# A change to a kernel

A Trainium2 kernel in Tile for eight cores. Each change is traced through the code before it is run; then its result is given, and at the end why.

## The inputs

From the reference program:

~~~python
kernel_name = 'mk_cond_seq_d2_seqx_r8_71e28d'
~~~

The reference program's inputs, by name, type and shape, before any split over the cores:

~~~text
x: bfloat16 [4, 256, 256]
cond_2048: bfloat16 [4, 256]
mask_1x1xSxS_ff0: bfloat16 [1, 1, 256, 256]
L0_cond_W_ada: bfloat16 [512, 256]
L0_cond_b_ada: bfloat16 [512]
L0_cond_Wq: bfloat16 [256, 256]
L0_cond_Wkd: bfloat16 [64, 256]
L0_cond_Wku: bfloat16 [64, 64]
L0_cond_Wvu: bfloat16 [64, 64]
L0_cond_Wo: bfloat16 [256, 256]
L1_cond_Wqkv: bfloat16 [768, 256]
L1_cond_q_bias: bfloat16 [256]
L1_cond_v_bias: bfloat16 [256]
L1_cond_scale_mul_log: bfloat16 [1, 16, 1, 1]
L1_cond_Wproj: bfloat16 [256, 256]
L1_cond_bproj: bfloat16 [256]
L1_cond_Wada: bfloat16 [1536, 256]
L1_cond_bada: bfloat16 [1536]
L1_cond_Wfc1: bfloat16 [1024, 256]
L1_cond_bfc1: bfloat16 [1024]
L1_cond_Wfc2: bfloat16 [256, 1024]
L1_cond_bfc2: bfloat16 [256]
~~~

## The kernel

This version passes the check below.

~~~python
import numpy as np
import ml_dtypes
from concourse import bass, mybir
from concourse.libnrt import (
    PhysicalAddress,
    get_dma_mask_from_physical,
    logical_to_physical_core_id,
)
F32 = mybir.dt.float32
BF = mybir.dt.bfloat16
H16 = mybir.dt.float16
ACT = mybir.ActivationFunctionType
ALU = mybir.AluOpType
AX = mybir.AxisListType
NEG = -1.0e30
PAIR = ("core_a", "core_b")
def input_shard_spec():
    return {
        "x": (PAIR, None, None),
        "cond_2048": (PAIR, None),
        "mask_1x1xSxS_ff0": (None, None, "hbm", None),
        "L0_cond_Wq": ("hbm", None),
        "L0_cond_Wku": ("hbm", None),
        "L0_cond_Wvu": ("hbm", None),
    }
def _consts():
    bf = ml_dtypes.bfloat16
    idx = np.arange(256)
    blk = idx // 128
    masked = ((np.abs(idx[None] - idx[:, None]) > 32) & ~((idx % 64 == 0)[None])) | (
        blk[None] > blk[:, None]
    )
    m = np.where(masked, NEG, 0.0).astype(np.float32)
    eye = np.eye(128, dtype=np.float32)
    r16 = np.zeros((16, 16), np.float32)
    for d in range(8):
        r16[d + 8, d] = -1.0
        r16[d, d + 8] = 1.0
    rot = np.kron(np.eye(8, dtype=np.float32), r16)
    m0 = m[0:128, 0:128]
    m1 = m[128:256, :]
    m1s = np.concatenate([m1[:, 96:256], m1[:, [0, 64]]], axis=1)
    ex = np.zeros((32, 288), np.float32)
    for j in range(4):
        for e in range(2):
            g = j // 2
            c = 32 * j + 16 * e
            ex[16 * g : 16 * g + 16, c : c + 16] = 0.25 * np.eye(16)
            ex[16 * g : 16 * g + 16, 128 + c : 128 + c + 16] = 0.25 * r16
    ex[:, 256:288] = np.eye(32)
    exp = np.zeros((128, 288), np.float32)
    exp[:32] = ex
    on = np.zeros((128, 64), np.float32)
    on[:, 0:16] = 1.0
    on[:, 48:64] = 1.0
    bo = np.kron(np.eye(8, dtype=np.float32), np.ones((16, 16), np.float32))
    even = ((np.arange(128) // 16) % 2 == 0).astype(np.float32)
    cb = np.concatenate([eye, rot, exp, on, bo, m0, m1s, m1], axis=1).astype(bf)
    freqs = 1.0 / 10000.0 ** (np.arange(0, 16, 2) / 16.0)
    ang = idx[:, None] * freqs[None, :]
    p = np.arange(128) % 8
    cos = np.cos(ang)[:, p].T
    sin = np.sin(ang)[:, p].T
    ch = np.concatenate([cos, sin, even[:, None], 1.0 - even[:, None]], axis=1).astype(np.float16)
    return cb, ch
def kernel(tc, ins, outs):
    nc = tc.nc
    cb_np, ch_np = _consts()
    cb_d = nc.inline_tensor(cb_np, name="cst_bf")
    ch_d = nc.inline_tensor(ch_np, name="cst_h")
    V, S, P, T = nc.vector, nc.scalar, nc.gpsimd, nc.tensor
    ET = mybir.EngineType
    POOL = [ET.Pool]
    ordered = {ET.PE, ET.Activation, ET.DVE, ET.Pool, ET.SP}
    with tc.sbuf_pool(name="sb", bufs=1) as sb, tc.psum_pool(name="ps", bufs=1) as ps, tc.manual_schedule(engines=ordered):
        def t(name, shape, dt):
            return sb.tile(shape, dt, name=name)
        def bank(i, name):
            return ps.tile([128, 512], F32, tag="b%d" % i, name=name)
        def bc(ap, n):
            return ap.unsqueeze(1).broadcast_to([ap.shape[0], n, ap.shape[1]])
        def mm(out, lhsT, rhs, start, stop):
            T.matmul(out, lhsT=lhsT, rhs=rhs, start=start, stop=stop, skip_group_check=True)
        S.preload_act_table_set("natural_log_exp_and_others")
        brow = t("brow", [1, 4096], BF)
        offs, pos = {}, 0
        def row(q, name):
            nonlocal pos
            n = ins[name].shape[0]
            q.dma_start(out=brow[:, pos : pos + n], in_=ins[name][:].unsqueeze(0))
            offs[name] = pos
            pos += n
        def br(name, lo, n):
            return brow[:, offs[name] + lo : offs[name] + lo + n]
        def wT(name, src, rows, cols):
            w = t(name, [128, cols // 128, rows], BF)
            nc.sync.dma_start_transpose(out=w[:], in_=src)
            return w
        CB, C0 = cb_np.shape[1], 736
        x = t("x", [128, 2, 256], BF)
        cb = t("cb", [128, CB], BF)
        wkv = t("wkv", [32, 2, 64], BF)
        wq = t("wq", [128, 256], BF)
        wkd = t("wkd", [64, 256], BF)
        cond = t("cond", [128, 2], BF)
        ch = t("ch", [128, 514], H16)
        nc.sync.dma_start(out=x[:], in_=ins["x"][0].rearrange("(t p) c -> p t c", p=128))
        nc.scalar.dma_start(out=cb[:, 0:C0], in_=cb_d[:, 0:C0])
        nc.gpsimd.dma_start(out=cond[:], in_=ins["cond_2048"][0].rearrange("(k p) -> p k", p=128))
        nc.gpsimd.dma_start(out=wkv[:, 0, :], in_=ins["L0_cond_Wku"][:, :])
        nc.gpsimd.dma_start(out=wkv[:, 1, :], in_=ins["L0_cond_Wvu"][:, :])
        wadaT0 = wT("wadaT0", ins["L0_cond_W_ada"][:, :], 512, 256)
        nc.scalar.dma_start(out=wkd[:], in_=ins["L0_cond_Wkd"][:, :])
        nc.scalar.dma_start(out=wq[:], in_=ins["L0_cond_Wq"][:, :])
        row(nc.sync, "L0_cond_b_ada")
        nc.gpsimd.dma_start(out=ch[:], in_=ch_d[:, :])
        nc.gpsimd.dma_start(out=cb[:, C0:CB], in_=cb_d[:, C0:CB])
        wadaT = wT("wadaT", ins["L1_cond_Wada"][:, :], 1536, 256)
        wqkvT = wT("wqkvT", ins["L1_cond_Wqkv"][:, :], 768, 256)
        wsqT = t("wsqT", [128, 2, 2, 256], BF)
        woT, wprojT = wsqT[:, 0, :, :], wsqT[:, 1, :, :]
        wfc1T = wT("wfc1T", ins["L1_cond_Wfc1"][:, :], 1024, 256)
        wfc2T = wT("wfc2T", ins["L1_cond_Wfc2"][:, :], 256, 1024)
        for n in ("q_bias", "v_bias", "bfc1"):
            row(nc.sync, "L1_cond_" + n)
        row(nc.gpsimd, "L1_cond_bada")
        sml = t("sml", [128, 2], BF)
        for k in range(2):
            nc.gpsimd.dma_start(
                out=sml[:, k : k + 1],
                in_=ins["L1_cond_scale_mul_log"][0, 8 * k : 8 * k + 8, 0, :].broadcast_to([8, 16]),
            )
        wsq = t("wsq", [128, 2, 2, 256], BF)
        for n, name in enumerate(("L0_cond_Wo", "L1_cond_Wproj")):
            nc.gpsimd.dma_start(out=wsq[:, n, :, :], in_=ins[name].rearrange("(b p) c -> p b c", p=128))
        pid = nc.gpsimd.partition_id()
        half = pid % 2
        xo = t("xo", [128, 256], BF)
        nc.gpsimd.dma_start(out=xo[:], in_=ins["x"][0][bass.ds(half * 128, 128), :])
        amask = t("amask", [128, 256], BF)
        msrc = ins["mask_1x1xSxS_ff0"][0, 0]
        nc.gpsimd.dma_start(out=amask[:, 0:128], in_=msrc[:, bass.ds(half * 128, 128)])
        nc.gpsimd.dma_start(out=amask[:, 128:256], in_=msrc[:, bass.ds(128 - half * 128, 128)])
        for n in ("bproj", "bfc2"):
            row(nc.gpsimd, "L1_cond_" + n)
        o = 0
        def take(w):
            nonlocal o
            r = cb[:, o : o + w]
            o += w
            return r
        eyerot = cb[:, 0:256]
        eye = take(128)
        take(128)
        ex = take(288)
        ones = take(64)
        bones = take(128)
        m0 = take(128)
        m1s = take(162)
        m1 = take(256)
        cos, sin = ch[:, 0:256], ch[:, 256:512]
        zz = t("zz", [128, 512], BF)
        V.memset(zz[:], 0.0)
        epsc = t("epsc", [128, 2], F32)
        V.memset(epsc[:, 0:1], 1e-5)
        V.memset(epsc[:, 1:2], 1e-6)
        l20 = t("l20", [128, 1], F32)
        V.memset(l20[:], float(10.0 * np.log(2.0)))
        add0 = t("add0", [128, 4], F32)
        V.memset(add0[:, 0:2], 1.0)
        V.memset(add0[:, 2:4], 0.0)
        add1 = t("add1", [128, 8], F32)
        V.memset(add1[:, 0:4], 1.0)
        V.memset(add1[:, 4:8], 0.0)
        lneps = t("lneps", [128, 1], F32)
        V.memset(lneps[:], 1e-24)
        onr = t("onr", [1, 128], BF)
        V.memset(onr[:], 1.0)
        vp = t("vp", [128, 2, 2, 2, 32], BF)
        V.memset(vp[:], 0.0)
        vall = t("vall", [128, 2, 512], BF)
        V.memset(vall[:, 0, :], 0.0)
        kall = t("kall", [128, 2, 256], BF)
        ybuf = t("ybuf", [128, 2, 128], BF)
        gbuf = t("gbuf", [128, 8, 256], BF)
        P.memset(gbuf[:], 0.0)
        def fill(b, n):
            for _ in range(n):
                mm(b[:], zz[:, 0:128], zz[:], True, True)
        def warm(i, n, tag):
            fill(bank(i, "warm" + tag), n)
        warm(7, 8, "a")
        def stats(xin, n, eps_i, tag):
            st = t("st" + tag, [128, n, 6], F32)
            mv = t("mv" + tag, [128, n, 2], F32)
            rs = t("rs" + tag, [128, n], F32)
            for i in range(n):
                V.bn_stats(out=st[:, i, :], in_=xin(i))
            for i in range(n):
                V.bn_aggr(out=mv[:, i, :], in_=st[:, i, :])
            S.activation(out=rs[:], in_=mv[:, :, 1], func=ACT.Ln, bias=epsc[:, eps_i : eps_i + 1])
            S.activation(out=rs[:], in_=rs[:], func=ACT.Exp, scale=-0.5)
            return mv, rs
        xn = t("xn", [128, 2, 256], H16)
        eyeh = t("eyeh", [128, 128], H16)
        mv0, rs0 = stats(lambda i: x[:, i, :], 2, 0, "a")
        V.tensor_copy(out=eyeh[:], in_=eye)
        for i in range(2):
            V.tensor_scalar(out=xn[:, i, :], in0=x[:, i, :], scalar1=mv0[:, i, 0:1], scalar2=rs0[:, i : i + 1], op0=ALU.subtract, op1=ALU.mult)
        pa = bank(3, "pa")
        for i in range(4):
            for k in range(2):
                mm(pa[:, i : i + 1], wadaT0[:, k, 128 * i : 128 * i + 128], cond[:, k : k + 1], i + k == 0, False)
        pw = bank(6, "pw")
        mm(pw[0:64, 0:256], wkv[:, 0, :], ex[0:32, 0:256], True, True)
        mm(pw[0:64, 256:288], wkv[:, 1, :], ex[0:32, 256:288], True, True)
        wkvT = t("wkvT", [64, 288], BF)
        S.copy(out=wkvT[:], in_=pw[0:64, 0:288])
        wqT = t("wqT", [128, 2, 256], BF)
        wkvE = t("wkvE", [128, 2, 288], H16)
        hT = t("hT", [128, 2, 256], H16)
        phs, pks = [], []
        for k in range(2):
            ph = bank(k, "ph%d" % k)
            for i in range(2):
                mm(ph[:, 128 * i : 128 * i + 128], xn[:, i, 128 * k : 128 * k + 128], eyeh[:], True, True)
            phs.append(ph)
        for i in range(4):
            mm(pa[:, i : i + 1], br("L0_cond_b_ada", 128 * i, 128), onr[:, 0:1], False, True)
        for k in range(2):
            pk = bank((4, 2)[k], "pk%d" % k)
            mm(pk[:, 0:288], wkd[:, 128 * k : 128 * k + 128], wkvT[:], True, True)
            pks.append(pk)
        pqs = [bank((5, 6)[k], "pq%d" % k) for k in range(2)]
        for k in range(2):
            mm(pqs[k][:, 0:256], wq[:, 128 * k : 128 * k + 128], eyerot, True, True)
        mod0 = t("mod0", [128, 4], F32)
        V.tensor_tensor(out=mod0[:], in0=pa[:, 0:4], in1=add0[:], op=ALU.add)
        S.activation(out=hT[:, 0, :], in_=phs[0][:, 0:256], func=ACT.Identity, bias=mod0[:, 2:3], scale=mod0[:, 0:1])
        V.tensor_scalar(out=hT[:, 1, :], in0=phs[1][:, 0:256], scalar1=mod0[:, 1:2], scalar2=mod0[:, 3:4], op0=ALU.mult, op1=ALU.add)
        S.copy(out=wkvE[:, 0, :], in_=pks[0][:, 0:288])
        V.tensor_copy(out=wkvE[:, 1, :], in_=pks[1][:, 0:288])
        S.copy(out=wqT[:, 0, :], in_=pqs[0][:, 0:256])
        V.tensor_copy(out=wqT[:, 1, :], in_=pqs[1][:, 0:256])
        warm(7, 2, "a2")
        kb, rkb, qb_, rqb = bank(7, "kb"), bank(4, "rkb"), bank(5, "qb_"), bank(2, "rqb")
        for dst, w, off in ((rkb, wkvE, 128), (kb, wkvE, 0), (rqb, wqT, 128), (qb_, wqT, 0)):
            for k in range(2):
                mm(dst[:, 0:256], w[:, k, off : off + 128], hT[:, k, :], k == 0, k == 1)
        pv = bank(1, "pv")
        for i in range(2):
            for k in range(2):
                mm(pv[:, 32 * i : 32 * i + 32], hT[:, k, 128 * i : 128 * i + 128], wkvE[:, k, 256:288], k == 0, k == 1)
        sB = [bank((0, 3, 6, 4)[j], "sB%d" % j) for j in range(4)]
        for j in range(4):
            mm(sB[j][:, 0:324], eye, bc(m1s, 2), True, False)
        cf = t("cf", [128, 2], F32)
        V.tensor_copy(out=cf[:], in_=ch[:, 512:514])
        qk = t("qk", [128, 2, 256], H16)
        rqk = t("rqk", [128, 2, 256], H16)
        t1 = t("t1", [128, 2, 256], H16)
        t2 = t("t2", [128, 2, 256], H16)
        qe = t("qe", [128, 2, 2, 128], H16)
        S.copy(out=rqk[:, 1, :], in_=rkb[:, 0:256])
        S.copy(out=rqk[:, 0, :], in_=rqb[:, 0:256])
        V.tensor_tensor(out=t1[:, 1, :], in0=kb[:, 0:256], in1=cos, op=ALU.mult)
        V.tensor_tensor(out=t2[:, 1, :], in0=rqk[:, 1, :], in1=sin, op=ALU.mult)
        V.tensor_tensor(out=t1[:, 0, :], in0=qb_[:, 0:256], in1=cos, op=ALU.mult)
        V.tensor_tensor(out=qk[:, 1, :], in0=t1[:, 1, :], in1=t2[:, 1, :], op=ALU.add)
        V.tensor_tensor(out=t2[:, 0, :], in0=rqk[:, 0, :], in1=sin, op=ALU.mult)
        V.tensor_tensor(out=qk[:, 0, :], in0=t1[:, 0, :], in1=t2[:, 0, :], op=ALU.add)
        qsrc = qk[:, 0, :].rearrange("p (t q) -> p t q", t=2)
        V.tensor_scalar(out=qe[:, :, 0, :], in0=qsrc, scalar1=cf[:, 0:1], scalar2=None, op0=ALU.mult)
        pvr = pv[:, 0:64].rearrange("p (t g d) -> p t g d", t=2, g=2)
        for e in range(2):
            S.copy(out=vp[:, :, :, e, 16 * e : 16 * e + 16], in_=pvr)
        S.activation(out=qe[:, :, 1, :], in_=qsrc, func=ACT.Identity, scale=cf[:, 1:2])
        sl = t("sl", [128, 2], F32)
        S.activation(out=sl[:], in_=cond[:], func=ACT.Exp, scale=-1.0)
        V.tensor_scalar(out=sl[:], in0=sl[:], scalar1=1.0, scalar2=None, op0=ALU.add)
        V.reciprocal(out=sl[:], in_=sl[:])
        slb = t("slb", [128, 2], BF)
        V.tensor_tensor(out=slb[:], in0=cond[:], in1=sl[:], op=ALU.mult)
        sA = [bank((2, 1)[n], "sA%d" % n) for n in range(2)]
        tB, tA = {}, {}
        def mask_tB(j, bi):
            b = tB[j] = bank(bi, "tB%d" % j)
            for k in range(2):
                mm(b[:, 256 * k : 256 * k + 256], m1[:, 128 * k : 128 * k + 128], bc(eye, 2), k == 0, False)
        for n in range(2):
            for h in range(2):
                mm(sA[n][:, 256 * h : 256 * h + 256], eye, bc(m0, 2), h == 0, False)
        mask_tB(0, 7)
        mask_tB(1, 5)
        def qk_sA(js):
            for e in range(2):
                for j in js:
                    r = slice(32 * j, 32 * j + 32)
                    c = 256 * (j // 2) + 128 * e
                    mm(sA[j % 2][:, c : c + 128], qe[r, 0, e, :], qk[r, 1, 0:128], False, True)
        def qk_tB(js):
            for k in range(2):
                for j in js:
                    r = slice(32 * j, 32 * j + 32)
                    mm(tB[j][:, 256 * k : 256 * k + 256], qk[r, 1, 128 * k : 128 * k + 128], qe[r, 1, :, :], False, False)
        for e in range(2):
            for j in range(4):
                r = slice(32 * j, 32 * j + 32)
                mm(sB[j][:, 162 * e : 162 * e + 160], qe[r, 1, e, :], qk[r, 1, 96:256], False, True)
            for j in range(4):
                r = slice(32 * j, 32 * j + 32)
                mm(sB[j][:, 162 * e + 160 : 162 * e + 162], qe[r, 1, e, :], qk[r, 1, 0:128:64], False, True)
        qk_sA((0, 1))
        qk_tB((0, 1))
        nm = t("nm", [128, 2, 4, 2], BF)
        def max_sB(j):
            V.tensor_reduce(out=nm[:, 1, j, :], in_=sB[j][:, 0:324].rearrange("p (e k) -> p e k", e=2), axis=AX.X, op=ALU.max, negate=True)
        def max_sA(j):
            c = 256 * (j // 2)
            V.tensor_reduce(out=nm[:, 0, j, :], in_=sA[j % 2][:, c : c + 256].rearrange("p (e k) -> p e k", e=2), axis=AX.X, op=ALU.max, negate=True)
        max_sB(0)
        max_sB(1)
        max_sA(0)
        max_sA(1)
        max_sB(2)
        max_sB(3)
        pA = t("pA", [128, 4, 256], BF)
        pB = t("pB", [128, 4, 512], BF)
        def max_tB(j):
            tv = tB[j][:].rearrange("p (k e q) -> p k e q", k=2, e=2)
            for e in range(2):
                mm(tv[:, :, e, :], nm[:, 1, j, e : e + 1].broadcast_to([128, 128]), bc(eye, 2), False, True)
            S.activation(out=pB[:, j, :], in_=tB[j][:], func=ACT.Exp)
        max_tB(0)
        mask_tB(2, 0)
        max_tB(1)
        mask_tB(3, 3)
        qk_tB((2, 3))
        qk_sA((2, 3))
        max_sA(2)
        max_sA(3)
        max_tB(2)
        max_tB(3)
        for j in range(4):
            tA[j] = bank((6, 4, 7, 5)[j], "tA%d" % j)
            mm(tA[j][:, 0:256], m0, bc(eye, 2), True, False)
        for j in range(4):
            r = slice(32 * j, 32 * j + 32)
            mm(tA[j][:, 0:256], qk[r, 1, 0:128], qe[r, 0, :, :], False, False)
        for j in range(4):
            for e in range(2):
                mm(tA[j][:, 128 * e : 128 * e + 128], nm[:, 0, j, e : e + 1].broadcast_to([128, 128]), eye, False, True)
            S.activation(out=pA[:, j, :], in_=tA[j][:, 0:256], func=ACT.Exp)
        def normalise(dst, py, psm, rc):
            S.activation(out=rc, in_=psm, func=ACT.Ln)
            S.activation(out=rc, in_=rc, func=ACT.Exp, scale=-1.0)
            V.tensor_tensor(out=dst, in0=py, in1=rc, op=ALU.mult)
        yT = t("yT", [128, 256], BF)
        rc0 = t("rc0", [128, 256], F32)
        pyB, psB = bank(2, "pyB"), bank(1, "psB")
        for dst, wsel in ((psB, lambda k, j, e: ones[:, 32 * e : 32 * e + 32]), (pyB, lambda k, j, e: vp[:, k, j // 2, e, :])):
            for k in range(2):
                for e in range(2):
                    for j in range(4):
                        mm(dst[32 * j : 32 * j + 32, 0:128], wsel(k, j, e), pB[:, j, 256 * k + 128 * e : 256 * k + 128 * e + 128], k + e == 0, k + e == 2)
        normalise(yT[:, 128:256], pyB[:, 0:128], psB[:, 0:128], rc0[:, 128:256])
        pyA, psA = bank(0, "pyA"), bank(3, "psA")
        for dst, wsel in ((psA, lambda j, e: ones[:, 32 * e : 32 * e + 32]), (pyA, lambda j, e: vp[:, 0, j // 2, e, :])):
            for e in range(2):
                for j in range(4):
                    mm(dst[32 * j : 32 * j + 32, 0:128], wsel(j, e), pA[:, j, 128 * e : 128 * e + 128], e == 0, e == 1)
        normalise(yT[:, 0:128], pyA[:, 0:128], psA[:, 0:128], rc0[:, 0:128])
        for n, bi in ((0, 5), (1, 4)):
            b = bank(bi, "psq%d" % n)
            for k in range(2):
                for i in range(2):
                    mm(b[:, 256 * k + 128 * i : 256 * k + 128 * i + 128], wsq[:, n, i, 128 * k : 128 * k + 128], eye, True, True)
            S.copy(out=wsqT[:, n, :, :].rearrange("p k n -> p (k n)"), in_=b[:])
        pc = bank(7, "pc")
        for i in range(8):
            for k in range(2):
                mm(pc[:, i : i + 1], wadaT[:, k, 512 + 128 * i : 640 + 128 * i], slb[:, k : k + 1], i + k == 0, False)
        for i in range(8):
            mm(pc[:, i : i + 1], br("L1_cond_bada", 512 + 128 * i, 128), onr[:, 0:1], False, True)
        mod1 = t("mod1", [128, 8], F32)
        sh2 = t("sh2", [128, 2], BF)
        V.tensor_tensor(out=mod1[:], in0=pc[:, 0:8], in1=add1[:], op=ALU.add)
        V.tensor_copy(out=sh2[:], in_=mod1[:, 6:8])
        gam = t("gam", [128, 512], F32)
        def transfer(arm, target, src, dst, sem, engines):
            dphys = logical_to_physical_core_id(target, arm.node_id_4, trn_type="TRN2")
            mask = get_dma_mask_from_physical(int(arm) % 128, dphys) & engines
            pa = PhysicalAddress.from_phys(dphys)
            return bass.RemoteDMATransfer(
                dma_engine_mask=mask,
                srcs=[src],
                dsts=[bass.Dst(dst, rid=pa.rid, pnc=pa.pnc, write_sem=sem.sem)],
            )
        wprojG = t("wprojG", [128, 2, 256], BF)
        wfc2G = t("wfc2G", [128, 8, 256], BF)
        bpg = t("bpg", [1, 512], BF)
        wfc1S = t("wfc1S", [128, 2, 1024], BF)
        def rest(cc):
            for arm in tc.SwitchCoreId(POOL, n=128):
                me = arm.logical % 2
                base = arm.logical - me
                cc.remote_dma_fused(
                    [transfer(arm, base + i, yT[:, 128 * i : 128 * i + 128], ybuf[:, me, :], cc.sems[0], (0x00FF, 0xFF00)[i]) for i in range(2)]
                )
            cc.wait_inc(cc.sems[0], 16, acquire=[ybuf[:]])
            smc = t("smc", [128, 2], F32)
            V.tensor_scalar(out=smc[:], in0=sml[:], scalar1=float(np.log(np.float32(100.0))), scalar2=float(10.0 * np.log(2.0)), op0=ALU.min, op1=ALU.add)
            xb = bank(5, "xb")[:, 0:256]
            mm(xb, eye, xo[:], True, False)
            pg = bank(6, "pg")
            for k in range(2):
                mm(pg[:], slb[:, k : k + 1].broadcast_to([128, 128]), wadaT[:, k, 0:512], k == 0, False)
            for s in range(2):
                mm(xb, ybuf[:, s, :], woT[:, s, :], False, s == 1)
            mm(pg[:], onr[:], br("L1_cond_bada", 0, 512), False, True)
            def ln_T(xb, i_scale, tag, acts):
                mv, rs = stats(lambda i: xb, 1, 1, tag)
                xc = t("xc" + tag, [128, 256], BF)
                V.tensor_scalar(out=xc[:], in0=xb, scalar1=mv[:, 0, 0:1], scalar2=None, op0=ALU.subtract)
                dg = t("dg" + tag, [128, 128], H16)
                V.tensor_scalar(out=dg[:], in0=eye, scalar1=rs[:], scalar2=None, op0=ALU.mult)
                h = t("h" + tag, [128, 2, 128], BF)
                if acts:
                    S.copy(out=gam[:], in_=pg[:])
                    P.tensor_tensor(out=wprojG[:], in0=wprojT, in1=bc(gam[:, 0:256], 2), op=ALU.mult)
                else:
                    S.preload_act_table(ACT.Gelu_apprx_tanh)
                    ph = bank(3, "ph" + tag)
                    for k in range(2):
                        mm(ph[:, 128 * k : 128 * k + 128], xc[:, 128 * k : 128 * k + 128], dg[:], k == 0, k == 1)
                    V.tensor_copy(out=h[:].rearrange("p k n -> p (k n)"), in_=ph[:, 0:256])
                    return h
                for k in range(2):
                    ph = bank((3, 7)[k], "ph%s%d" % (tag, k))
                    mm(ph[:, 0:128], xc[:, 128 * k : 128 * k + 128], dg[:], True, True)
                    sc, sh = mod1[:, i_scale + k : i_scale + k + 1], mod1[:, 4 + i_scale + k : 5 + i_scale + k]
                    if k == 0 and acts:
                        S.activation(out=h[:, k, :], in_=ph[:, 0:128], func=ACT.Identity, bias=sh, scale=sc)
                    else:
                        V.tensor_scalar(out=h[:, k, :], in0=ph[:, 0:128], scalar1=sc, scalar2=sh, op0=ALU.mult, op1=ALU.add)
                return h
            pk1, pq1, pv1 = bank(0, "pk1"), bank(1, "pq1"), bank(2, "pv1")
            for i in range(2):
                mm(pq1[:, 128 * i : 128 * i + 128], br("L1_cond_q_bias", 128 * i, 128), onr[:], i == 0, False)
            mm(pv1[:, 0:256], onr[:], br("L1_cond_v_bias", 0, 256), True, False)
            warm(4, 3, "c")
            h1 = ln_T(xb, 0, "b", True)
            x1h = t("x1h", [128, 2, 256], BF)
            S.copy(out=x1h[:, 0, :], in_=xb)
            V.tensor_tensor(out=x1h[:, 1, :], in0=xb, in1=x1h[:, 0, :], op=ALU.subtract)
            for i in range(2):
                for k in range(2):
                    mm(pk1[:, 128 * i : 128 * i + 128], wqkvT[:, k, 256 + 128 * i : 384 + 128 * i], h1[:, k, :], k == 0, k == 1)
            for i in range(2):
                for k in range(2):
                    mm(pq1[:, 128 * i : 128 * i + 128], wqkvT[:, k, 128 * i : 128 + 128 * i], h1[:, k, :], False, k == 1)
            def v_proj():
                for k in range(2):
                    mm(pv1[:, 0:256], h1[:, k, :], wqkvT[:, k, 512:768], False, k == 1)
            sq = t("sq", [128, 2, 256], BF)
            rn = t("rn", [128, 2, 256], F32)
            S.activation(out=sq[:, 1, :], in_=pk1[:, 0:256], func=ACT.Square)
            S.activation(out=sq[:, 0, :], in_=pq1[:, 0:256], func=ACT.Square)
            psk, psq = bank(3, "psk"), bank(4, "psq")
            mm(psk[:, 0:256], bones, sq[:, 1, :], True, True)
            v_proj()
            mm(psq[:, 0:256], bones, sq[:, 0, :], True, True)
            def smask(key, bi):
                b = bs[key] = bank(bi, "s1_%d%d" % key)
                mm(b[:], eye, bc(amask[:], 2), True, False)
            def t_mask(key, bi):
                b = tr[key] = bank(bi, "t1_%d%d" % key)
                for k in range(2):
                    mm(b[:, 256 * k : 256 * k + 256], amask[:, 128 * k : 128 * k + 128], bc(eye, 2), k == 0, False)
            bs, tr = {}, {}
            smask((0, 0), 6)
            smask((0, 1), 7)
            vv = vall[:, 0, :].rearrange("p (g e d) -> p g e d", g=8, e=2)
            for e in range(2):
                V.tensor_copy(out=vv[:, :, e, 16 * e : 16 * e + 16], in_=pv1[:, 0:256].rearrange("p (g e d) -> p g e d", g=8, e=2)[:, :, e, :])
            rq = [t("rq%d" % i, [128, 128], F32) for i in range(2)]
            V.tensor_scalar(out=rn[:, 0, :], in0=psq[:, 0:256], scalar1=1e-24, scalar2=None, op0=ALU.max)
            S.activation(out=rn[:, 1, :], in_=psk[:, 0:256], func=ACT.Ln, scale=float(2.0**20), bias=lneps[:])
            S.activation(out=rn[:, 1, :], in_=rn[:, 1, :], func=ACT.Exp, scale=-0.5, bias=l20[:])
            S.activation(out=rn[:, 0, :], in_=rn[:, 0, :], func=ACT.Ln, scale=float(2.0**20))
            for i in range(2):
                S.activation(out=rq[i][:], in_=rn[:, 0, 128 * i : 128 * i + 128], func=ACT.Exp, scale=-0.5, bias=smc[:, i : i + 1])
            V.scalar_tensor_tensor(out=kall[:, 0, :], in0=rn[:, 1, :], scalar=1e12, in1=pk1[:, 0:256], op0=ALU.min, op1=ALU.mult)
            q1 = [t("q1_%d" % i, [128, 2, 128], BF) for i in range(2)]
            for e in range(2):
                V.scalar_tensor_tensor(out=q1[0][:, e, :], in0=pq1[:, 0:128], scalar=cf[:, e : e + 1], in1=rq[0][:], op0=ALU.mult, op1=ALU.mult)
            qn = t("qn", [128, 128], BF)
            V.tensor_tensor(out=qn[:], in0=pq1[:, 128:256], in1=rq[1][:], op=ALU.mult)
            for e in range(2):
                S.activation(out=q1[1][:, e, :], in_=qn[:], func=ACT.Identity, scale=cf[:, e : e + 1])
            for key, bi in (((0, 2), 2), ((0, 3), 3), ((1, 0), 4)):
                smask(key, bi)
            t_mask((0, 0), 5)
            t_mask((0, 1), 0)
            for src, sem in ((kall, 1), (vall, 2)):
                for arm in tc.SwitchCoreId(POOL, n=128):
                    peer = arm.logical + 1 - 2 * (arm.logical % 2)
                    cc.remote_dma_fused([transfer(arm, peer, src[:, 0, :], src[:, 1, :], cc.sems[sem], 0xFFFF)])
            cc.wait_inc(cc.sems[1], 16, acquire=[kall[:, 1, :]])
            cc.wait_inc(cc.sems[2], 16, acquire=[vall[:, 1, :]])
            P.tensor_tensor(out=bpg[:, 0:256], in0=br("L1_cond_bproj", 0, 256), in1=gam[0:1, 0:256], op=ALU.mult)
            P.tensor_tensor(out=bpg[:, 256:512], in0=br("L1_cond_bfc2", 0, 256), in1=gam[0:1, 256:512], op=ALU.mult)
            P.tensor_tensor(out=wfc2G[:], in0=wfc2T[:], in1=bc(gam[:, 256:512], 8), op=ALU.mult)
            for k in range(2):
                P.tensor_scalar(out=wfc1S[:, k, :], in0=wfc1T[:, k, :], scalar1=mod1[:, 2 + k : 3 + k], scalar2=None, op0=ALU.mult)
            kv = kall[:].rearrange("p s (i n) -> p s i n", i=2)
            va = vall[:].rearrange("p s (g e d) -> p s g e d", g=8, e=2)
            nm1 = t("nm1", [128, 2, 4, 2], BF)
            pT = t("pT", [128, 2, 4, 512], BF)
            def s_qk1(key, e):
                i, j = key
                r = slice(32 * j, 32 * j + 32)
                mm(bs[key][:, 256 * e : 256 * e + 256], q1[i][r, e, :], kv[r, :, i, :], False, True)
            def s_qk(keys):
                for e in range(2):
                    for key in keys:
                        s_qk1(key, e)
            def t_qk1(key, k):
                i, j = key
                r = slice(32 * j, 32 * j + 32)
                mm(tr[key][:, 256 * k : 256 * k + 256], kv[r, k, i, :], q1[i][r, :, :], False, False)
            def t_qk(keys):
                for k in range(2):
                    for key in keys:
                        t_qk1(key, k)
            def rowmax(key):
                i, j = key
                V.tensor_reduce(out=nm1[:, i, j, :], in_=bs[key][:].rearrange("p (e k) -> p e k", e=2), axis=AX.X, op=ALU.max, negate=True)
            def t_max(key):
                i, j = key
                tv = tr[key][:].rearrange("p (k e q) -> p k e q", k=2, e=2)
                for e in range(2):
                    mm(tv[:, :, e, :], nm1[:, i, j, e : e + 1].broadcast_to([128, 128]), bc(eye, 2), False, True)
                S.activation(out=pT[:, i, j, :], in_=tr[key][:], func=ACT.Exp)
            s_qk([(0, j) for j in range(4)])
            t_qk([(0, 0), (0, 1)])
            for key in ((0, 0), (0, 1), (0, 2), (0, 3)):
                rowmax(key)
            smask((1, 1), 1)
            t_max((0, 0))
            t_mask((0, 2), 6)
            t_max((0, 1))
            t_mask((0, 3), 7)
            smask((1, 2), 2)
            for n in range(2):
                t_qk1((0, 2), n)
                t_qk1((0, 3), n)
                s_qk1((1, 0), n)
                s_qk1((1, 1), n)
            s_qk([(1, 2)])
            for key in ((1, 0), (1, 1), (1, 2)):
                rowmax(key)
            t_max((0, 2))
            smask((1, 3), 3)
            t_max((0, 3))
            t_mask((1, 0), 5)
            t_mask((1, 1), 0)
            for n in range(2):
                s_qk1((1, 3), n)
                t_qk1((1, 0), n)
                t_qk1((1, 1), n)
            rowmax((1, 3))
            t_max((1, 0))
            t_max((1, 1))
            t_mask((1, 2), 4)
            t_mask((1, 3), 1)
            t_qk([(1, 2), (1, 3)])
            t_max((1, 2))
            t_max((1, 3))
            xb2 = bank(5, "xb2")[:, 0:256]
            rc1 = t("rc1", [128, 256], F32)
            oT = t("oT", [128, 256], BF)
            for i, b0, b1 in ((0, 6, 7), (1, 2, 3)):
                py1, ps1 = bank(b0, "py1%d" % i), bank(b1, "ps1%d" % i)
                for dst, wsel in ((ps1, lambda k, j, e: ones[:, 32 * e : 32 * e + 32]), (py1, lambda k, j, e: va[:, k, 4 * i + j, e, :])):
                    for k in range(2):
                        for e in range(2):
                            for j in range(4):
                                mm(dst[32 * j : 32 * j + 32, 0:128], wsel(k, j, e), pT[:, i, j, 256 * k + 128 * e : 256 * k + 128 * e + 128], k + e == 0, k + e == 2)
                normalise(oT[:, 128 * i : 128 * i + 128], py1[:, 0:128], ps1[:, 0:128], rc1[:, 128 * i : 128 * i + 128])
            for n in range(2):
                mm(xb2, eye, x1h[:, n, :], n == 0, False)
            mm(xb2, onr[:], bpg[:, 0:256], False, False)
            for s in range(2):
                mm(xb2, oT[:, 128 * s : 128 * s + 128], wprojG[:, s, :], False, s == 1)
            pu = [bank(m, "pu%d" % m) for m in range(2)]
            for m in range(8):
                mm(pu[m // 4][:, 128 * (m % 4) : 128 * (m % 4) + 128], br("L1_cond_bfc1", 128 * m, 128), onr[:], m % 4 == 0, False)
            for m in range(8):
                for k in range(2):
                    mm(pu[m // 4][:, 128 * (m % 4) : 128 * (m % 4) + 128], wfc1T[:, k, 128 * m : 128 * m + 128], sh2[:, k : k + 1].broadcast_to([128, 128]), False, False)
            h2 = ln_T(xb2, 2, "c", False)
            mm(xb2, onr[:], bpg[:, 256:512], False, False)
            u = t("u", [128, 8, 128], BF)
            def fc1(m, k):
                mm(pu[m // 4][:, 128 * (m % 4) : 128 * (m % 4) + 128], wfc1S[:, k, 128 * m : 128 * m + 128], h2[:, k, :], False, k == 1)
            for m in range(8):
                fc1(m, 0)
            for g in range(2):
                for m in range(4 * g, 4 * g + 4):
                    fc1(m, 1)
                S.activation(out=u[:, 4 * g : 4 * g + 4, :].rearrange("p m n -> p (m n)"), in_=pu[g][:], func=ACT.Gelu_apprx_tanh)
            for m in range(8):
                mm(xb2, u[:, m, :], wfc2G[:, m, :], False, m == 7)
            res = gbuf[:, 0, :]
            S.copy(out=res[:], in_=xb2)
            halves = (slice(0, 64), slice(64, 128))
            parts = [(slice(0, 128), range(1, 4)), (halves[0], range(4, 8)), (halves[1], range(4, 8))]
            for arm in tc.SwitchCoreId(POOL, n=256):
                rank = arm.logical % 8
                root = arm.logical - rank
                phys = [logical_to_physical_core_id(root + r, arm.node_id_4, trn_type="TRN2") for r in range(8)]
                for g, (hp, ranks) in enumerate(parts):
                    incs = sum(bin(get_dma_mask_from_physical(phys[r], phys[0])).count("1") for r in ranks)
                    if rank in ranks:
                        cc.remote_dma_fused([transfer(arm, root, res[hp, :], gbuf[hp, rank, :], cc.sems[3 + g], 0xFFFF)])
                    if rank == 0:
                        cc.wait_inc(cc.sems[3 + g], incs, acquire=[gbuf[hp, ranks[0] : ranks[-1] + 1, :]])
            ov = outs[0][:, :, :].flatten_outer_dims().rearrange("(r p) c -> p r c", p=128)
            nc.sync.dma_start(out=ov[:, 0:4, :], in_=gbuf[:, 0:4, :])
            nc.scalar.dma_start(out=ov[halves[0], 4:8, :], in_=gbuf[halves[0], 4:8, :])
            nc.sync.dma_start(out=ov[halves[1], 4:8, :], in_=gbuf[halves[1], 4:8, :])
        with tc.collective(replica_groups=[list(range(8))], shared_outs=[ybuf[:], kall[:, 1, :], vall[:, 1, :], gbuf[:, 1:8, :]], sems=6) as cc:
            rest(cc)
~~~

## The check

Each version is built for the chip and then run in the instruction-level simulator with its race detector on. The run must end, and the outputs must be finite and agree with the reference within bounds. A version can fail by a data race, a semaphore race, a deadlock, NaN or inf, wrong values, a read of memory that it has not written, or a refusal by the build. The simulator fills memory that was never written with NaN and refuses most reads of bytes that still belong to an earlier tile. Tile gives a tile its slot at its first write; tiles of one tag take their slots in the order in which the code first writes them, while other ready work may be reordered; a deadlock over slots is found when the kernel is built.

## Change 1, to the kernel above

~~~diff
--- before.py
+++ after.py
@@ -225,8 +225,9 @@
             for i in range(2):
                 mm(ph[:, 128 * i : 128 * i + 128], xn[:, i, 128 * k : 128 * k + 128], eyeh[:], True, True)
             phs.append(ph)
-        for i in range(4):
-            mm(pa[:, i : i + 1], br("L0_cond_b_ada", 128 * i, 128), onr[:, 0:1], False, True)
+            if k == 0:
+                for i in range(4):
+                    mm(pa[:, i : i + 1], br("L0_cond_b_ada", 128 * i, 128), onr[:, 0:1], False, True)
         for k in range(2):
             pk = bank((4, 2)[k], "pk%d" % k)
             mm(pk[:, 0:288], wkd[:, 128 * k : 128 * k + 128], wkvT[:], True, True)
@@ -264,23 +265,19 @@
         S.copy(out=rqk[:, 1, :], in_=rkb[:, 0:256])
         S.copy(out=rqk[:, 0, :], in_=rqb[:, 0:256])
         V.tensor_tensor(out=t1[:, 1, :], in0=kb[:, 0:256], in1=cos, op=ALU.mult)
+        V.tensor_tensor(out=t1[:, 0, :], in0=qb_[:, 0:256], in1=cos, op=ALU.mult)
+        V.tensor_tensor(out=t2[:, 0, :], in0=rqk[:, 0, :], in1=sin, op=ALU.mult)
         V.tensor_tensor(out=t2[:, 1, :], in0=rqk[:, 1, :], in1=sin, op=ALU.mult)
-        V.tensor_tensor(out=t1[:, 0, :], in0=qb_[:, 0:256], in1=cos, op=ALU.mult)
+        V.tensor_tensor(out=qk[:, 0, :], in0=t1[:, 0, :], in1=t2[:, 0, :], op=ALU.add)
         V.tensor_tensor(out=qk[:, 1, :], in0=t1[:, 1, :], in1=t2[:, 1, :], op=ALU.add)
-        V.tensor_tensor(out=t2[:, 0, :], in0=rqk[:, 0, :], in1=sin, op=ALU.mult)
-        V.tensor_tensor(out=qk[:, 0, :], in0=t1[:, 0, :], in1=t2[:, 0, :], op=ALU.add)
-        qsrc = qk[:, 0, :].rearrange("p (t q) -> p t q", t=2)
-        V.tensor_scalar(out=qe[:, :, 0, :], in0=qsrc, scalar1=cf[:, 0:1], scalar2=None, op0=ALU.mult)
+        for ti in (1, 0):
+            for e in range(2):
+                V.tensor_scalar(out=qe[:, ti, e, :], in0=qk[:, 0, 128 * ti : 128 * ti + 128], scalar1=cf[:, e : e + 1], scalar2=None, op0=ALU.mult)
         pvr = pv[:, 0:64].rearrange("p (t g d) -> p t g d", t=2, g=2)
         for e in range(2):
             S.copy(out=vp[:, :, :, e, 16 * e : 16 * e + 16], in_=pvr)
-        S.activation(out=qe[:, :, 1, :], in_=qsrc, func=ACT.Identity, scale=cf[:, 1:2])
         sl = t("sl", [128, 2], F32)
         S.activation(out=sl[:], in_=cond[:], func=ACT.Exp, scale=-1.0)
-        V.tensor_scalar(out=sl[:], in0=sl[:], scalar1=1.0, scalar2=None, op0=ALU.add)
-        V.reciprocal(out=sl[:], in_=sl[:])
-        slb = t("slb", [128, 2], BF)
-        V.tensor_tensor(out=slb[:], in0=cond[:], in1=sl[:], op=ALU.mult)
         sA = [bank((2, 1)[n], "sA%d" % n) for n in range(2)]
         tB, tA = {}, {}
         def mask_tB(j, bi):
@@ -339,6 +336,10 @@
         qk_sA((2, 3))
         max_sA(2)
         max_sA(3)
+        V.tensor_scalar(out=sl[:], in0=sl[:], scalar1=1.0, scalar2=None, op0=ALU.add)
+        V.reciprocal(out=sl[:], in_=sl[:])
+        slb = t("slb", [128, 2], BF)
+        V.tensor_tensor(out=slb[:], in0=cond[:], in1=sl[:], op=ALU.mult)
         max_tB(2)
         max_tB(3)
         for j in range(4):
@@ -376,6 +377,20 @@
                 for i in range(2):
                     mm(b[:, 256 * k + 128 * i : 256 * k + 128 * i + 128], wsq[:, n, i, 128 * k : 128 * k + 128], eye, True, True)
             S.copy(out=wsqT[:, n, :, :].rearrange("p k n -> p (k n)"), in_=b[:])
+        mS = t("mS", [128, 4, 256], BF)
+        mT = t("mT", [128, 4, 256], BF)
+        for h in range(2):
+            b = bank((1, 2)[h], "mT%d" % h)
+            for c in range(2):
+                for k in range(2):
+                    w = amask[:, 128 * k + 64 * h + 32 * c : 128 * k + 64 * h + 32 * c + 32]
+                    mm(b[:, 256 * c + 128 * k : 256 * c + 128 * k + 128], bc(w, 4), eye, True, True)
+            V.tensor_copy(out=mT[:, 2 * h : 2 * h + 2, :].rearrange("p c n -> p (c n)"), in_=b[:])
+        for h in range(2):
+            b = bank((0, 3)[h], "mS%d" % h)
+            for c in range(2):
+                mm(b[:, 256 * c : 256 * c + 256], bc(eye[:, 64 * h + 32 * c : 64 * h + 32 * c + 32], 4), amask[:], True, True)
+            S.copy(out=mS[:, 2 * h : 2 * h + 2, :].rearrange("p c n -> p (c n)"), in_=b[:])
         pc = bank(7, "pc")
         for i in range(8):
             for k in range(2):
@@ -413,10 +428,10 @@
             xb = bank(5, "xb")[:, 0:256]
             mm(xb, eye, xo[:], True, False)
             pg = bank(6, "pg")
-            for k in range(2):
-                mm(pg[:], slb[:, k : k + 1].broadcast_to([128, 128]), wadaT[:, k, 0:512], k == 0, False)
             for s in range(2):
                 mm(xb, ybuf[:, s, :], woT[:, s, :], False, s == 1)
+            for k in range(2):
+                mm(pg[:], slb[:, k : k + 1].broadcast_to([128, 128]), wadaT[:, k, 0:512], k == 0, False)
             mm(pg[:], onr[:], br("L1_cond_bada", 0, 512), False, True)
             def ln_T(xb, i_scale, tag, acts):
                 mv, rs = stats(lambda i: xb, 1, 1, tag)
@@ -477,6 +492,18 @@
                 b = tr[key] = bank(bi, "t1_%d%d" % key)
                 for k in range(2):
                     mm(b[:, 256 * k : 256 * k + 256], amask[:, 128 * k : 128 * k + 128], bc(eye, 2), k == 0, False)
+            def masks(keys):
+                for c in range(4):
+                    for side, (i, j), bi in keys:
+                        if c == 0:
+                            (bs if side == "s" else tr)[i, j] = bank(bi, "%s1g%d%d" % (side, i, j))
+                        b = (bs if side == "s" else tr)[i, j]
+                        r = slice(32 * j, 32 * j + 32)
+                        if side == "s":
+                            rhs = bc(mS[r, c, :], 2)
+                        else:
+                            rhs = mT[r, c, :].rearrange("p (k q) -> p k q", k=2).unsqueeze(2).broadcast_to([32, 2, 2, 128])
+                        mm(b[32 * c : 32 * c + 32, :], eye[r, 32 * j : 32 * j + 32], rhs, True, False)
             bs, tr = {}, {}
             smask((0, 0), 6)
             smask((0, 1), 7)
@@ -546,34 +573,29 @@
             t_qk([(0, 0), (0, 1)])
             for key in ((0, 0), (0, 1), (0, 2), (0, 3)):
                 rowmax(key)
-            smask((1, 1), 1)
             t_max((0, 0))
-            t_mask((0, 2), 6)
             t_max((0, 1))
-            t_mask((0, 3), 7)
-            smask((1, 2), 2)
+            masks([("s", (1, 1), 1), ("t", (0, 2), 6), ("t", (0, 3), 7)])
             for n in range(2):
                 t_qk1((0, 2), n)
                 t_qk1((0, 3), n)
                 s_qk1((1, 0), n)
                 s_qk1((1, 1), n)
-            s_qk([(1, 2)])
-            for key in ((1, 0), (1, 1), (1, 2)):
-                rowmax(key)
+            rowmax((1, 0))
+            rowmax((1, 1))
             t_max((0, 2))
-            smask((1, 3), 3)
             t_max((0, 3))
-            t_mask((1, 0), 5)
-            t_mask((1, 1), 0)
+            masks([("s", (1, 2), 2), ("s", (1, 3), 3), ("t", (1, 0), 5), ("t", (1, 1), 0)])
             for n in range(2):
+                s_qk1((1, 2), n)
                 s_qk1((1, 3), n)
                 t_qk1((1, 0), n)
                 t_qk1((1, 1), n)
+            rowmax((1, 2))
             rowmax((1, 3))
             t_max((1, 0))
             t_max((1, 1))
-            t_mask((1, 2), 4)
-            t_mask((1, 3), 1)
+            masks([("t", (1, 2), 4), ("t", (1, 3), 1)])
             t_qk([(1, 2), (1, 3)])
             t_max((1, 2))
             t_max((1, 3))
~~~

### Trace

1. The hunks in order.
 - Bias matmuls into `pa` (b3) move between `ph0` and `ph1`.
 - The RoPE vector ops are reordered, and `qe` is now written by four `V.tensor_scalar` instead of one V op and one S op. The `sl`/`slb` vector ops are cut here.
 - The `sl`/`slb` ops reappear after `max_sA(3)`.
 - New SBUF tiles `mS` and `mT` (each [128,4,256] BF) are built through banks 1, 2, 0, 3.
 - The `pg` (b6) matmuls with `slb` move after the `ybuf` matmuls into `xb` (b5).
 - New `masks(keys)` writes 32x32 tile matmuls into `bs`/`tr` banks.
 - The layer-1 score section replaces seven `smask`/`t_mask` calls by three `masks` calls and regroups `s_qk1`, `t_qk1`, `rowmax`.

2. `pa` hunk. Under `if k == 0`, `i` runs 0..3 after the inner `i` loop is over, so the rebinding harms nothing, and `phs.append(ph)` has already run. The group's `start` was given at `i + k == 0` of the earlier `wadaT0` loop, over bank 3. The `ph` matmuls with start True are in banks 0 and 1, so they do not clear bank 3's bits. The bias still adds. `mod0` reads `pa` later. Closed.

3. RoPE. V order is now t1[1], t1[0], t2[0], t2[1], qk[0], qk[1]. `t2[:, 0, :]` needs `rqk[:, 0, :]`, the second S copy, which waits only on `rqb`. Each sum follows both of its products. Then `for ti in (1, 0): for e in range(2)` writes `qe[:, 1, 0]`, `qe[:, 1, 1]`, `qe[:, 0, 0]`, `qe[:, 0, 1]`. The source `qk[:, 0, 128*ti : 128*ti+128]` equals the old `qsrc` t-slice, and `cf[:, e:e+1]` gives both former scalars. All four blocks are covered, and `cf` is written before. The operands are SBUF fp16 with an F32 pointer scalar, legal for VectorE. Closed.

4. Could PE stall through those changes? Bank 7 (`kb`) is freed by t1[1], bank 5 (`qb_`) by t1[0], bank 2 by an S copy, and bank 1 (`pv`) by the two `vp` copies on S. None of these V or S instructions waits on a PE instruction later than the projections. No cycle.

5. `slb`. `sl` is still written by the S Exp before the new V lines. The first reader of `slb` is the `pc` loop, which is later in the code, so the name exists and the bytes are written. V has no PE-dependent wait in that block beyond `max_sA(3)`, whose inputs come from `qk_sA((2, 3))`. Closed.

6. What do `mT` and `mS` hold? With `lhsT = bc(w, 4)`, stationary column 32a+m holds `w[:, m]`. For `mT`, out[32a+m, n] = amask[n, 128k+64h+32c+m]. First trip h=0, c=0, k=0 uses columns 0..31; last trip h=1, c=1, k=1 uses 128+64+32=224..255. The copy for h goes to `mT[:, 2h:2h+2]`, so `mT[32a+m, C, 128k+q]` = amask[q, 128k+32C+m]. For `mS`, out[32a+m, n] = amask[64h+32c+m, n], hence `mS[32a+m, C, n]` = amask[32C+m, n]. Every output element has one nonzero product, so the BF copy is exact. All four C slots are written.

7. Is the stationary operand legal? It has a partition dim of step one row, then [0,4],[1,32], so 128 columns with the zero step in the free dimension. The Trainium skill, on SBUF, takes partitions from dim 0 and treats each later dim as an element step along the partition; that form fits. `nm[...].broadcast_to([128, 128])` is already a zero-step stationary, but with a single free dim. A builder check on the number of stationary dims is not printed; the printed lines show moving operands of two free dims against a flat output, not this. A small residual risk stays here.

8. Banks for the build. Bank 1 goes psB → mT0 → pq1; bank 2 pyB → mT1 → pv1; bank 0 pyA → mS0 → pk1; bank 3 psA → mS1 → `phb0`. psB is freed by S Ln, the others by the two V multiplies and the second Ln. PE order is psA, pyA, psq0, psq1, mT0, mT1, mS0, mS1, pc. S order is Ln/Exp B, Ln/Exp A, two `wsqT` copies, two `mS` copies. V order is both multiplies, then the two `mT` copies, then `mod1`. Each wait points to something earlier, so no cycle. Each bank matmul uses start True and stop True on disjoint columns; clearing bits does not clear data, so the four 128-column pieces survive. `amask` is loaded by two Pool DMAs covering columns 0:128 and 128:256 long before, and Tile orders the read.

9. `pg` moved. PE now waits at `mm(xb, ybuf[:, s, :], ...)` before `pg`. Does Pool need `pg` before `cc.wait_inc(cc.sems[0], 16, ...)`? Pool's send uses `yT` only; its first use of `gam` comes after. No cycle. The two groups are in different banks, each with its own start. `S.copy(out=gam[:], in_=pg[:])` still follows all `pg` writes.

10. `masks` values. For key (i,j): `eye[r, 32j:32j+32]` with r=32j..32j+31 is a 32x32 identity. For side "s", b[32c+m, e, n] = mS[32j+m, c, n] = amask[32c+m, n], the same as the old `smask`. For side "t", the rhs `[32, 2, 2, 128]` walks k, e, q, so b[32c+m, k, e, q] = mT[32j+m, c, 128k+q] = amask[q, 128k+32c+m], the same as the old `t_mask`. Sizes: 2·256 = 512 and 2·2·128 = 512 columns, one bank.

11. Written bits. Each `masks` matmul has start True, on one quadrant c and all 512 columns. The Trainium skill's PSUM page has first_mm clear the bank only in the quadrants written, so c=1 leaves quadrant 0's bits set. After c=3 all four quadrants are set, and `s_qk1`/`t_qk1` with start False add. Those follow the entire `masks` call in PE order.

12. Row-tile conflict within one bank? The PSUM page warns that different row tiles writing one bank at once collide. In a `masks` call each bank has one key, so one row tile j for every c. First call: bank 1 j=1, bank 6 j=2, bank 7 j=3. Second: bank 2 j=2, bank 3 j=3, bank 5 j=0, bank 0 j=1. Third: bank 4 j=2, bank 1 j=3. The QK matmul for the key uses the same rows `32*j`. Then `t_max` uses all 128 rows, which include that tile's rows, and MATMULs complete in order. The tile position (32j, 32c) agrees with the operand and output starts, as the TensorE page requires.

13. Slots for scores. First call: bank 1 from pq1 (last readers Square and the q1/qn vector ops), 6 and 7 from s(0,0), s(0,1) after their `rowmax`. Second: 2 and 3 after `rowmax` of (0,2), (0,3); 5 and 0 after the Exp of t(0,0), t(0,1). Third: 4 and 1 after `rowmax((1, 0))`, `rowmax((1, 1))`, which V has before `rowmax((1, 2))` and need QK matmuls earlier on PE. Then `xb2` takes 5 after Exp t(1,0), py/ps take 6, 7, 2, 3, and pu takes 0, 1. No cycle.

14. Coverage. s keys (0,0..3) and (1,0) come from `smask`; (1,1), (1,2), (1,3) from `masks`. t keys (0,0), (0,1) from `t_mask`; the other six from `masks`. Every key gets both e (s) or both k (t), one `rowmax`, and one `t_max`. The QK for (1,2) now sits in the second n loop, before its `rowmax`. Nothing is missed. `bs`, `tr` are bound before the first call of `masks`.

15. Weighing. No semaphore, shared output or remote transfer is altered, and the SBUF growth is 4 KiB per partition. The riskiest new access is the 32x32 mask write ahead of the accumulating QK; it closes on `r = slice(32 * j, 32 * j + 32)` being the same in both and on c covering all quadrants. What remains is the builder's view of the two-dim stationary from `bc(w, 4)`. The forecast is a pass.

Verdict before the run: it passes the check (chance of passing: 83 in 100).

### Result

The version was refused by the build.

~~~text
AssertionError: matmul: the stationary operand (lhsT) lowers to [[256, 128], [0, 4], [1, 32]], which must be a [K, M] pattern with exactly one free dimension (got 3 dims including the partition dim); slice or rearrange lhsT so its free dims merge (the compiler back end: "RHS AP can only have one free dimension")
~~~

## Trying a fix

Step 7 flagged this stationary. The `[[256, 128], [0, 4], [1, 32]]` is `bc(w, 4)` over `amask`; `mS` repeats the slip with `eye`. Both need one free dimension, so each 32-column slice goes out four times, once per output quadrant, as `psB` does, without a staging tile.

~~~diff
--- before.py
+++ after.py
@@ -385,10 +385,12 @@
                 for k in range(2):
                     w = amask[:, 128 * k + 64 * h + 32 * c : 128 * k + 64 * h + 32 * c + 32]
-                    mm(b[:, 256 * c + 128 * k : 256 * c + 128 * k + 128], bc(w, 4), eye, True, True)
+                    for a in range(4):
+                        mm(b[32 * a : 32 * a + 32, 256 * c + 128 * k : 256 * c + 128 * k + 128], w, eye, True, True)
             V.tensor_copy(out=mT[:, 2 * h : 2 * h + 2, :].rearrange("p c n -> p (c n)"), in_=b[:])
         for h in range(2):
             b = bank((0, 3)[h], "mS%d" % h)
             for c in range(2):
-                mm(b[:, 256 * c : 256 * c + 256], bc(eye[:, 64 * h + 32 * c : 64 * h + 32 * c + 32], 4), amask[:], True, True)
+                for a in range(4):
+                    mm(b[32 * a : 32 * a + 32, 256 * c : 256 * c + 256], eye[:, 64 * h + 32 * c : 64 * h + 32 * c + 32], amask[:], True, True)
             S.copy(out=mS[:, 2 * h : 2 * h + 2, :].rearrange("p c n -> p (c n)"), in_=b[:])
         pc = bank(7, "pc")
~~~

Each stationary becomes a `[128, 32]` slice, and `a` covers all 128 output partitions with the values intended. All these matmuls use the full 128 rows, so no row tiles mix, and a later start clears bits but no data. The patch issues 48 small matmuls for 12 and adds no SBUF. The remaining risk is a fault hidden behind the refusal, chiefly the `mT` moving operand with three free dimensions in `masks`. A pass is expected. Chance of passing: 84 in 100.

The patched version passed the check.

The pass confirms that both mask-building lines now build and give values within bounds, and that the three-free-dimension `rhs` in `masks` is accepted; it was not run on a chip. The patch cures the fault and keeps all of the change, at the price of 48 matmuls in place of 12. Both lines were patched in one run, so neither was tested alone, and the `mS` line's own refusal was never seen.

## Why change 1 failed

The deciding rule comes from the message: a stationary operand is [K, M] with exactly one free dimension. A zero step over the copies followed by a unit step over 32 columns cannot merge into one step. The kernel before the change met the rule because `bc(...)` views were passed to `mm` only as `rhs`, and each `lhsT` had one free dimension after slicing. Since the build refuses the version, no program exists.

The trace in hindsight. Step 7 reached the right operand and judged it wrongly. It let "that form fits" rest on the SBUF page, which fixes where partitions come from and how later dims are encoded. That is a rule for operands in general, and a stationary must also meet the narrower one in the message. The step noted that the printed lines show two free dimensions on moving operands, yet kept only a small risk.

The passing code pointed the other way. `bc(eye, 2)` and `bc(m1s, 2)` are `rhs`, while `nm[...].broadcast_to([128, 128])`, a stationary with a zero step, has one free dimension. Step 15 carried the doubt forward as what remained and still forecast a pass.

Step 1 miscounts: nine `smask`/`t_mask` calls are replaced, not seven, which matches the 3, 4 and 2 keys given to the three `masks` calls. Step 12 is carried by its finding that the mask and QK matmuls of one bank use one row tile; in-order completion would not by itself rule out a conflict between different row tiles.

To carry over. When a change passes a broadcast view such as `bc(...)`, or any other view of several free dimensions, as `lhsT`, write out its free dimensions and check that they merge into one. Repeated 32-column blocks of a stationary do not merge, even though views of that kind, such as `bc(eye, 2)`, are accepted as moving operands.
